# A change to a kernel

A Trainium2 kernel in raw Bass. Each change is traced through the code before it is run; then its result is given, and at the end why.

## The inputs

From the reference program:

~~~python
kernel_name = 'mk_gps_d2_gnn_r32_a1f4c3'
~~~

The reference program's inputs, by name, type and shape:

~~~text
x: float32 [3125, 256]
src: int32 [53125]
dst: int32 [53125]
L0_gnn_eps_down: float32 []
L0_gnn_W1_down: float32 [256, 64]
L0_gnn_lng_down: float32 [64]
L0_gnn_lnb_down: float32 [64]
L0_gnn_W2_down: float32 [64, 256]
L0_gnn_eps_up: float32 []
L0_gnn_W1_up: float32 [256, 64]
L0_gnn_lng_up: float32 [64]
L0_gnn_lnb_up: float32 [64]
L0_gnn_W2_up: float32 [64, 256]
L0_gnn_ln1_g: float32 [256]
L0_gnn_ln1_b: float32 [256]
L0_gnn_ln2_g: float32 [256]
L0_gnn_ln2_b: float32 [256]
L0_gnn_dir_emb: float32 [2, 256]
L0_mix_Wqkv: float32 [768, 256]
L0_mix_ln1_g: float32 [256]
L0_mix_ln1_b: float32 [256]
L0_mix_W1: float32 [256, 256]
L0_mix_b1: float32 [256]
L0_mix_W2: float32 [256, 256]
L0_mix_b2: float32 [256]
L0_mix_ln2_g: float32 [256]
L0_mix_ln2_b: float32 [256]
L0_ffn_gamma: float32 [256]
L0_ffn_beta: float32 [256]
L0_ffn_Wr: float32 [256, 8]
L0_ffn_br: float32 [8]
L0_ffn_W1: float32 [8, 256, 512]
L0_ffn_b1: float32 [8, 512]
L0_ffn_W2: float32 [8, 512, 256]
L0_ffn_b2: float32 [8, 256]
L1_gnn_W1: float32 [256, 256]
L1_gnn_b1: float32 [256]
L1_gnn_W2: float32 [256, 256]
L1_gnn_att_src: float32 [256]
L1_gnn_att_dst: float32 [256]
L1_gnn_b2: float32 [256]
L1_mix_Wq: float32 [256, 256]
L1_mix_Wkv: float32 [512, 256]
L1_mix_Wproj: float32 [256, 256]
L1_mix_bproj: float32 [256]
L1_ffn_gate_w: float32 [256, 16]
L1_ffn_gate_b: float32 [16]
L1_ffn_w1: float32 [16, 256, 512]
L1_ffn_w2: float32 [16, 256, 512]
L1_ffn_w3: float32 [16, 512, 256]
~~~

## The kernel

This version passes the check below. Parts that the changes do not touch are left out, as marked.

~~~python
from contextlib import ExitStack
import concourse.bass as bass
from concourse import mybir
F32 = mybir.dt.float32
F32R = mybir.dt.float32r
BF16 = mybir.dt.bfloat16
F16 = mybir.dt.float16
I32 = mybir.dt.int32
ALU = mybir.AluOpType
ACT = mybir.ActivationFunctionType
AX = mybir.AxisListType
NODES = 3125
EDGES = 53125
C = 256
KC = C // 128
ROWS = 125
TILES = NODES // ROWS
GROUP = 5
GROUPS = TILES // GROUP
# ... lines 20 to 34 left out
START = 4
# ... lines 36 to 42 left out
def rows_dma(eng, out, in_, sem):
    eng.dma_start(out[0:DMA_ROWS], in_[0:DMA_ROWS]).then_inc(sem, 16)
    eng.dma_start(out[DMA_ROWS:ROWS], in_[DMA_ROWS:ROWS]).then_inc(sem, 16)
# ... lines 46 to 58 left out
        for sem in self.sems[self.stage % 2][:count]:
# ... lines 60 to 65 left out
    def sb(self, name, shape, dt=F32):
        return self.stack.enter_context(self.nc.sbuf_tensor(f"{self.stage}_{name}", list(shape), dt))
    def ps(self, name, shape=(128, 512), dt=F32):
        return self.stack.enter_context(self.nc.psum_tensor(f"{self.stage}_{name}", list(shape), dt))
    def sem(self, name):
        assert name not in self.signals
        self.signals[name] = self.unused.pop(0)
        return self.signals[name]
    def block(self, **how):
        return self.stack.enter_context(self.nc.Block(**how))
def carry(eng, tick):
    eng.nop().then_inc(tick, 1)
def layer_norm_stats(dve, nc, src, stats, mv, var_eps, n):
# ... lines 79 to 81 left out
    for u in range(n):
        nc.vector.bn_aggr(mv[:, u, :], stats[:, u, :])
    dve.drain()
    return nc.vector.tensor_scalar(var_eps[:], mv[:, :, 1], LN_EPS, None, ALU.add)
def layer_norm_affine(dve, nc, src, out, mv, std, rstd, std_ready, value, gain, shift):
    for u in range(GROUP):
        nc.vector.scalar_tensor_tensor(out(u), src(u), mv[:, u, 0:1], gain, ALU.subtract, ALU.mult)
# ... lines 89 to 92 left out
        last = nc.vector.scalar_tensor_tensor(out(u), out(u), rstd[:, u:u + 1], shift, ALU.mult, ALU.add)
# ... lines 94 to 106 left out
def transpose_group(nc, K, rows, banks):
    for k in range(KC):
        for u in range(GROUP):
            out = banks[k][:, u * ROWS:(u + 1) * ROWS] if u < 4 else banks[2][:, k * ROWS:(k + 1) * ROWS]
            last = nc.tensor.transpose(out, rows[:, u, k * 128:(k + 1) * 128], K.ident_f[0:ROWS, 0:ROWS])
    return last
# ... lines 113 to 116 left out
        last = nc.scalar.activation(dst[:, k, 4 * ROWS:GROWS], banks[2][:, k * ROWS:(k + 1) * ROWS], fn, **more)
# ... lines 118 to 139 left out
def after_first(eng, body):
    with eng.Fori(0, GROUPS // 2) as i:
# ... lines 142 to 163 left out
def pair_rows(K, sp, g, sem):
    tiles = slice(g * GROUP, (g + 1) * GROUP)
    view = K.pair[0:2 * NODES].rearrange("(n t p) c -> n p t c", n=2, p=ROWS)
    rows_dma(sp, K.XN[:, tiles, :], view[0, :, tiles, :], sem)
    rows_dma(sp, K.Y[:, tiles, :], view[1, :, tiles, :], sem)
def front(nc, K, stage, w_y, y_width, w_kv, w_q, y_scale, x_from=None, x_landed=None, next_sems=0, edges=None):
    with ExitStack() as st:
# ... lines 171 to 174 left out
        stats, mv = m.sb("stats", (ROWS, GROUP, 6)), m.sb("mv", (ROWS, GROUP, 2))
# ... lines 176 to 182 left out
        ps_t = [m.ps(f"ps_t{i}") for i in range(3)]
# ... lines 184 to 189 left out
        t_done, xt_ready, y_done, y_used, kv_done, kv_read, kv_exp, key_ready, key_used = (
            m.sem(n) for n in ("t_done", "xt_ready", "y_done", "y_used", "kv_done", "kv_read", "kv_exp",
# ... lines 192 to 200 left out
        def _(sp):
            def rows(g):
# ... lines 203 to 205 left out
                if x_from is not None:
                    rows_dma(sp, K.X[:, tiles, :],
# ... lines 208 to 223 left out
            for g in range(2, GROUPS):
                rows(g)
            if x_from is None:
                sp.wait_ge(var_ready, 1 + START)
                for n, group in enumerate((1, 2, 3)):
                    sp.wait_ge(x_added, group * 2 + START)
                    rows_dma(sp, K.tiles_in[n], K.adj[n:n + 1].rearrange("t p n -> (t p) n"), tile_in[n])
# ... lines 231 to 236 left out
        def _(dve):
# ... lines 238 to 245 left out
            def statistics(g, b):
# ... lines 247 to 255 left out
                layer_norm_stats(dve, nc, lambda u: K.X[:, g * GROUP + u, :], stats, mv, var_eps,
                                 GROUP).then_inc(var_ready, 1)
            def normalise(g, b):
# ... lines 259 to 261 left out
                dve.wait_ge(t_done, g + START)
                if edges is not None:
                    dve.wait_ge(xn_saved, g + START)
                for u in range(GROUP):
                    last = nc.vector.tensor_scalar(xn[:, u, :], K.X[:, g * GROUP + u, :], mv[:, u, 0:1],
# ... lines 267 to 275 left out
            def group(g, b, then):
# ... lines 277 to 313 left out
                if isinstance(g, int) and g == GROUPS - 1:
# ... lines 315 to 320 left out
            if edges is None:
                overlapped(dve, GROUPS, (statistics, normalise), group)
            else:
                statistics(0, 0)
                normalise(0, 0)
                for g in range(GROUPS - 1):
                    group(g, g % 2, lambda k: (statistics, normalise)[k](g + 1, (g + 1) % 2))
                group(GROUPS - 1, 0, lambda k: None)
        @block.gpsimd
        def _(pool):
# ... lines 331 to 340 left out
            if edges is not None:
                edges.numbers()
                for g in range(GROUPS):
                    save(g)
                    if g == GROUPS - 2:
                        edges.spread_spans(pool)
            else:
                for g in range(1, GROUPS):
                    add(g, g % 2)
        @block.scalar
        def _(act):
# ... lines 352 to 357 left out
            def transposed(g, b):
                act.wait_ge(t_done, g + 1 + START)
                copy_transposed(nc, xt[b], ps_t).then_inc(xt_ready, 1)
            def group(g, b, then):
# ... lines 362 to 377 left out
                for dst, fn in ((e_q, ACT.Exp), (r_q, ACT.Relu)):
                    last = copy_transposed(nc, dst, ps_t, fn)
                last.then_inc(q_read, 1)
            overlapped(act, GROUPS, (root, transposed), group)
        @block.tensor
        def _(pe):
# ... lines 384 to 392 left out
            def transposes(g, b):
                pe.wait_ge(xn_ready, g + 1 + START)
                pe.wait_ge(q_read, g + START)
                transpose_group(nc, K, xn, ps_t).then_inc(t_done, 1)
            def transposed(g, b):
                pe.wait_ge(xt_ready, g + 1 + START)
            def group(g, b, then):
# ... lines 400 to 417 left out
                for h in range(KC):
                    if h == 1:
                        key_value_sum(g, GROUP - 1)
                        if isinstance(g, int) and g == GROUPS - 1:
                            zero_bank(nc, K, acc, KC * 129, start=False).then_inc(sum_done, 1)
                    last = matmul_group(nc, ps_t, h, lambda k: wq[:, k, h * 128:(h + 1) * 128], xt[b])
                last.then_inc(q_done, 1)
            overlapped(pe, GROUPS, (transposes, transposed), group)
class MixDown:
    def __init__(self, nc, stack, D):
        def sb(name, shape):
            return stack.enter_context(nc.sbuf_tensor("md_" + name, list(shape), F32))
# ... lines 430 to 439 left out
    def load(self, sp, sem):
# ... lines 441 to 452 left out
        for n, row in enumerate((D[mix + "ln1_g"], D[mix + "ln2_g"], D[gnn + "ln1_g"])):
            sp.dma_start(self.wide[:, n, :], row.partition_broadcast(ROWS)).then_inc(sem, 16)
        sp.dma_start(self.flat[:], D[mix + "shift_rows"]).then_inc(sem, 16)
def mix_and_down(nc, K, D):
    W, N = K.md, (TILES + 1) // 2
    WIDE = 2 * ROWS
    with ExitStack() as st:
# ... lines 460 to 468 left out
        row, zr = ([m.sb(f"{n}{i}", (ROWS, 2, C)) for i in range(3)] for n in ("row", "zr"))
        den = m.sb("den", (ROWS, 2, KC, HPB))
        stats, mv = m.sb("stats", (ROWS, 2, 6)), m.sb("mv", (ROWS, 2, 2))
# ... lines 472 to 493 left out
        def _(sp):
            for i in range(EARLY):
                if i == 2:
                    sp.wait_ge(att_done, N + START)
                rows_dma(sp, K.adj_in[i], K.adj_t[i:i + 1].rearrange("t p n -> (t p) n"), first_in[i])
# ... lines 499 to 501 left out
        def _(dve):
# ... lines 503 to 507 left out
            def moments(s, n, src, which):
# ... lines 509 to 512 left out
                for u in range(n):
                    v.bn_aggr(mv[:, u, :], stats[:, u, :])
                dve.drain()
                v.tensor_scalar(neg[which][:, s % 4, 0:n], mv[:, 0:n, 0], -1.0, None, ALU.mult)
                v.tensor_scalar(var[which][:, s % 4, 0:n], mv[:, 0:n, 1], LN_EPS, None,
# ... lines 518 to 557 left out
            for s in range(-3, N + 6):
# ... lines 559 to 570 left out
                if live(s):
                    dve.wait_ge(row_done, s + 1 + START)
                    moments(s, tiles(s)[1], row[s % 3], ROW)
# ... lines 574 to 578 left out
        def _(act):
# ... lines 580 to 626 left out
            def rectified(s):
# ... lines 628 to 631 left out
                nc.scalar.activation(row[s % 3][:, 0:n, :], ps_w[0:ROWS, 0:n * C].rearrange("p (u c) -> p u c", c=C),
                                     ACT.Relu).then_inc(row_done, 1)
            def rectified(s):
# ... lines 635 to 638 left out
                nc.scalar.activation(row[s % 3][:, 0:n, :], ps_w[0:ROWS, 0:n * C].rearrange("p (u c) -> p u c", c=C),
                                     ACT.Relu).then_inc(row_done, 1)
            def rows(s):
# ... lines 642 to 644 left out
                normalise(s, zr[s % 3], row[s % 3], ROW, zr_done)
# ... lines 646 to 819 left out
class Edges:
    def __init__(self, nc, stack, banks):
        def sb(name, shape, dt=F32):
            return stack.enter_context(nc.sbuf_tensor("edges_" + name, list(shape), dt))
# ... lines 824 to 838 left out
        self.ends, self.row = sb("ends", (1, 2, WINS)), sb("row", (1, 2, WINS))
# ... lines 840 to 912 left out
    def chunks(self, dve):
        v, row, table, most = self.nc.vector, self.row, self.table, self.most_chunks
        v.tensor_scalar(row[:, 0, :], self.ends[:, 1, :], -1.0, float(CHUNK_ROWS), ALU.mult, ALU.add)
        dve.drain()
        v.tensor_scalar(row[:, 0, :], row[:, 0, :], float(CHUNKS), None, ALU.min)
        dve.drain()
        v.tensor_tensor(row[:, 1, :], self.ends[:, 0, :], row[:, 0, :], ALU.subtract)
        v.tensor_copy(table[:, 0:WINS], row[:, 0, :])
        dve.drain()
        v.tensor_reduce(most[:], row[:, 1, :], AX.X, ALU.max)
# ... lines 923 to 927 left out
def build_adjacency(nc, K, D):
    with ExitStack() as st:
# ... lines 930 to 940 left out
        ps_t = [m.ps(f"ps_t{i}", (128, 1024), BF16) for i in range(3)]
# ... lines 942 to 948 left out
        weights_in = m.sem("weights_in")
        more_ready, more_used = ([m.sem(n + str(i)) for i in range(2)] for n in ("more_ready", "more_used"))
        keyed, one_ready, win_done, win_read, t_done, t_read, stored, t_stored, tile_used = (
            m.sem(n) for n in ("keyed", "one_ready", "win_done", "win_read", "t_done", "t_read",
# ... lines 953 to 955 left out
        def _(sp):
            K.md.load(sp, weights_in)
            def store(t, b):
                sp.wait_ge(win_read, t * WPT + WPT + START)
                rows_dma(sp, K.adj[bass.ds(t, 1)].rearrange("t p n -> (t p) n"),
                         adj[b][:].rearrange("p t d -> p (t d)"), stored)
            def store_turned(t, b):
                sp.wait_ge(t_read, t + 1 + START)
                rows_dma(sp, K.adj_t[bass.ds(t, 1)].rearrange("t p n -> (t p) n"), adj_t[b][:], t_stored)
# ... lines 965 to 984 left out
            sp.wait_ge(weights_in, K.md.LOADS * 16 + START)
# ... lines 986 to 1022 left out
        def _(act):
# ... lines 1024 to 1043 left out
            def turned_copy(t, b, n):
                if n == 0:
                    act.wait_ge(t_done, t * 2 + 1 + START)
                    act.wait_ge(turn_used, t + 1 + START)
                nc.scalar.activation(
                    adj_t[b][:, n * 8 * ROWS:(n + 1) * 8 * ROWS].rearrange("p (u s) -> p u s", s=ROWS),
                    ps_t[n][0:ROWS, 0:8 * 128].rearrange("p (u s) -> p u s", s=128)[:, :, 0:ROWS],
# ... lines 1051 to 1055 left out
            def last_copy(t, b):
                act.wait_ge(t_done, t * 2 + 2 + START)
                nc.scalar.activation(adj_t[b][:, 24 * ROWS:NODES], ps_t[0][0:ROWS, 0:ROWS], ACT.Copy).then_inc(t_read, 1)
# ... lines 1059 to 1081 left out
        def _(pe):
# ... lines 1083 to 1104 left out
            def turn(t, b):
                pe.wait_ge(win_read, t * WPT + WPT + START)
                pe.wait_ge(t_read, t + START)
                for s in range(24):
                    last = nc.tensor.transpose(ps_t[s // 8][0:ROWS, (s % 8) * 128:(s % 8) * 128 + ROWS],
                                               adj[b][:, s, :], K.ident_b[0:ROWS, 0:ROWS])
                last.then_inc(t_done, 1)
# ... lines 1112 to 1117 left out
            def turn_last(t, b):
                pe.wait_ge(turned, t * 3 + 1 + START)
                nc.tensor.transpose(ps_t[0][0:ROWS, 0:ROWS], adj[b][:, 24, :],
                                    K.ident_b[0:ROWS, 0:ROWS]).then_inc(t_done, 1)
# ... lines 1122 to 1138 left out
def load_tiles(sp, buffers, source, arrived, used, loaded=False):
    def load(t, c):
        rows_dma(sp, buffers[c], source[bass.ds(t, 1)].rearrange("t p n -> (t p) n"), arrived[c])
# ... lines 1142 to 1160 left out
        def sb(name, shape):
            return stack.enter_context(nc.sbuf_tensor("gu_" + name, list(shape), F32))
# ... lines 1163 to 1177 left out
def gin_up(nc, K):
# ... lines 1179 to 1181 left out
    with ExitStack() as st:
# ... lines 1183 to 1196 left out
        def _(sp):
            def load(t):
                rows_dma(sp, adj_t[t % RING], K.adj_t[t:t + 1].rearrange("t p n -> (t p) n"), arrived[t % RING])
# ... lines 1200 to 1247 left out
        def _(dve):
# ... lines 1249 to 1251 left out
            for t in range(TILES):
# ... lines 1253 to 1263 left out
                if 14 <= t < 14 + 2 * GROUPS:
# ... lines 1265 to 1300 left out
class Slots:
    def __init__(self, nc, m, K, X, banks, hots):
        self.nc, self.K, self.X = nc, K, X
# ... lines 1304 to 1324 left out
        nc, X, L0 = self.nc, self.X, self.X.layer == 0
# ... lines 1326 to 1335 left out
    def count(self, pe):
        nc, K, X = self.nc, self.K, self.X
# ... lines 1338 to 1351 left out
        two_by_two(pe, GROUPS, place)
        zero_bank(nc, K, self.ps_r, 2 * S, start=False).then_inc(self.rows_found, 1)
    def find(self, dve):
        nc, K, X, L0 = self.nc, self.K, self.X, self.X.layer == 0
# ... lines 1356 to 1440 left out
        with dve.Fori(1, GROUPS // 2) as i:
            hots(i * 2, 0, i)
            hots(i * 2 + 1, 1, i)
        hots(GROUPS - 1, 0, GROUPS // 2)
        dve.wait_ge(self.rows_found, 1 + START)
        at, empty, to, from_ = (place_f[:, i, :] for i in range(4))
# ... lines 1447 to 1463 left out
def settle(nc, K, D, X):
    W, E, N = K.gu, X.n, (TILES + 1) // 2
    WIDE = 2 * ROWS
    with ExitStack() as st:
        m = Memory(nc, st, "settle", K.banks)
        wr, bias = m.sb("wr", (128, KC, E)), m.sb("bias", (ROWS, E))
        hid, row, zr, z = ([m.sb(f"{n}{i}", (ROWS, 2, w)) for i in range(3)]
                           for n, w in (("hid", 64), ("row", C), ("zr", C), ("z", C)))
# ... lines 1472 to 1475 left out
        mv = m.sb("mv", (ROWS, 4, 3, 2, 2))
# ... lines 1477 to 1483 left out
        ps_w, ps_t = ([m.ps(f"{n}{i}") for i in range(2)] for n in ("ps_w", "ps_t"))
# ... lines 1485 to 1496 left out
        w_in, weights_in, cols_in = (m.sem(n) for n in ("w_in", "weights_in", "cols_in"))
        stored = [m.sem(f"stored{i}") for i in range(3)]
        zh_done, turned, hid_t_done, w_done, w_used, zr_done, scaled, added, z_done, t_done, xt_done, l_done, l_used = (
            m.sem(n) for n in ("zh_done", "turned", "hid_t_done", "w_done", "w_used", "zr_done", "scaled", "added",
                               "z_done", "t_done", "xt_done", "l_done", "l_used"))
# ... lines 1502 to 1511 left out
        def _(sp):
# ... lines 1513 to 1516 left out
            for e in range(X.ring):
                X.load(sp, D, e, e, weights_in)
            for s in range(N):
                t, n = tiles(s)
                sp.wait_ge(z_done, s + 1 + START)
                rows_dma(sp, K.rows_dram[t:t + n].rearrange("t p c -> p t c"), z[s % 3][:, 0:n, :], stored[s % 3])
            sp.wait_ge(w_in, 32 + START)
            sp.wait_ge(cols_in, 32 + START)
            sp.wait_ge(weights_in, X.ring * X.parts * 16 + START)
# ... lines 1526 to 1528 left out
        def _(dve):
            v = nc.vector
            def moments(s, step, src, which):
# ... lines 1532 to 1535 left out
                for u in range(n):
                    last = v.bn_aggr(mv[:, step % 4, which, u, :], stats[:, u, :])
# ... lines 1538 to 1546 left out
            def rows(s, step):
# ... lines 1548 to 1551 left out
                v.tensor_tensor(row[s % 3][:, 0:n, :], ps_w[s % 2][0:ROWS, 0:n * C].rearrange("p (u c) -> p u c", c=C),
                                K.X1[:, t:t + n, :], ALU.add).then_inc(w_used, 1)
                dve.drain()
                v.tensor_scalar(row[s % 3][:, 0:n, :], row[s % 3][:, 0:n, :], 0.0, None, ALU.max)
                dve.drain()
                return moments(s, step, lambda u: row[s % 3][:, u, :], ROW)
# ... lines 1558 to 1573 left out
            def shifts(step):
# ... lines 1575 to 1584 left out
                v.scalar_tensor_tensor(shift[:, at], mv[:, at, :, :, 0], -1.0, rstd[:, at], ALU.mult,
                                       ALU.mult).then_inc(shift_ready, 1)
            v.memset(mv[:], 0.0)
# ... lines 1588 to 1618 left out
        def _(act):
# ... lines 1620 to 1633 left out
            def turned_rows(s):
                wide = tiles(s)[1] * ROWS
                act.wait_ge(t_done, s + 1 + START)
                if s >= 2:
                    act.wait_ge(l_done, s - 1 + START)
                for k in range(KC):
                    last = nc.scalar.activation(xt[s % 2][:, k, 0:wide], ps_t[s % 2][:, k * WIDE:k * WIDE + wide],
# ... lines 1641 to 1647 left out
            def rows(s, step):
                if s >= 3:
                    act.wait_ge(added, s - 2 + START)
                normalise(s, step, zr[s % 3], lambda u: row[s % 3][:, u, :], ROW, zr_done)
            def out(s, step):
                if s >= 3:
                    act.wait_ge(t_done, s - 2 + START)
# ... lines 1655 to 1657 left out
            def roots(step):
                at = step % 4
                act.wait_ge(mv_ready, step + 1 + START)
                nc.scalar.activation(std[:, at, OUT, :], mv[:, at, OUT, :, 1], ACT.Sqrt, bias=guards[:, 1:2],
                                     scale=1.0 + LN_EPS)
                nc.scalar.activation(std[:, at, HID:OUT, :], mv[:, at, HID:OUT, :, 1], ACT.Sqrt,
# ... lines 1664 to 1679 left out
                if live(s - 7):
                    out(s - 7, s)
            act.wait_ge(gap_ready, 1 + START)
            nc.scalar.activation(grown[:], gap[:], ACT.Exp).then_inc(grown_ready, 1)
        @block.gpsimd
        def _(pool):
            p = nc.gpsimd
            p.memset(guards[:, 0:1], LN_EPS)
            p.memset(guards[:, 1:2], LN_EPS * LN_EPS).then_inc(guards_made, 1)
            def gain(s):
                n = tiles(s)[1]
                pool.wait_ge(zr_done, s + 1 + START)
                p.tensor_tensor(zr[s % 3][:, 0:n, :], zr[s % 3][:, 0:n, :],
                                W.wide[:, 0, :].unsqueeze(1).broadcast_to([ROWS, n, C]), ALU.mult).then_inc(scaled, 1)
            def add(s):
                t, n = tiles(s)
                pool.wait_ge(scaled, s + 1 + START)
                p.tensor_tensor(K.X[:, t:t + n, :], K.X[:, t:t + n, :], zr[s % 3][:, 0:n, :], ALU.add).then_inc(added, 1)
            for s in range(N + 9):
                if live(s - 5):
                    gain(s - 5)
                    add(s - 5)
                if s == 8:
                    slots.number(pool)
                    K.banks.arm(pool, EXPERTS_SEMS)
        @block.tensor
        def _(pe):
            def turn(s):
                pe.wait_ge(zh_done, s + 1 + START)
                if s >= 1:
                    pe.wait_ge(hid_t_done, s + START)
                for u in range(tiles(s)[1]):
                    last = nc.tensor.transpose(ps_h[0:64, u * ROWS:(u + 1) * ROWS], zh[s % 2][:, u, :],
                                               K.ident_f[0:ROWS, 0:ROWS])
                last.then_inc(turned, 1)
            def rows(s):
                t, n = tiles(s)
                pe.wait_ge(hid_t_done, s + 1 + START)
                if s >= 2:
                    pe.wait_ge(w_used, s - 1 + START)
                for u in range(n):
                    last = nc.tensor.matmul(ps_w[s % 2][0:ROWS, u * C:(u + 1) * C],
                                            hid_t[s % 2][:, u * ROWS:(u + 1) * ROWS], W.w2[:], start=True, stop=True)
                last.then_inc(w_done, 1)
            def turn_rows(s):
                pe.wait_ge(z_done, s + 1 + START)
                if s >= 2:
                    pe.wait_ge(xt_done, s - 1 + START)
                for k in range(KC):
                    for u in range(tiles(s)[1]):
                        last = nc.tensor.transpose(ps_t[s % 2][:, k * WIDE + u * ROWS:k * WIDE + (u + 1) * ROWS],
                                                   z[s % 3][:, u, k * 128:(k + 1) * 128], K.ident_f[0:ROWS, 0:ROWS])
                last.then_inc(t_done, 1)
            def logits(s):
                n = tiles(s)[1]
                pe.wait_ge(xt_done, s + 1 + START)
                if s >= 2:
                    pe.wait_ge(l_used, s - 1 + START)
                for u in range(n):
                    for k in range(KC):
                        last = nc.tensor.matmul(ps_l[s % 2][0:ROWS, u * E:(u + 1) * E],
                                                xt[s % 2][:, k, u * ROWS:(u + 1) * ROWS], wr[:, k, :],
                                                start=(k == 0), stop=(k == KC - 1))
                last.then_inc(l_done, 1)
            pe.wait_ge(w_in, 32 + START)
            for s in range(N + 9):
                if live(s - 2):
                    rows(s - 2)
                if live(s - 8):
                    logits(s - 8)
                if live(s - 1):
                    turn(s - 1)
                if live(s - 7):
                    turn_rows(s - 7)
            slots.count(pe)
def route(nc, K, D, X, sums):
    E = X.n
    with ExitStack() as st:
        m = Memory(nc, st, "route1", K.banks)
        wr = m.sb("wr", (128, KC, E))
# ... lines 1760 to 1766 stand in the diff
        at_f = m.sb("at_f", (ROWS, TILES, 8))
        gap, grown, denom = (m.sb(n, (ROWS, TILES)) for n in ("gap", "grown", "denom"))
        ps_t = [m.ps(f"ps_t{i}") for i in range(3)]
        ps_l = [m.ps(f"ps_l{i}") for i in range(2)]
        slots = Slots(nc, m, K, X, [m.ps(n) for n in ("ps_p", "ps_s", "ps_r")], hot_buffers(m, X))
        pick, gate = slots.pick, slots.gate
        w_in, var_ready, std_ready, row_ready, saved, t_done, xt_ready, l_done, l_used, gap_ready, grown_ready = (
# ... lines 1774 to 1780 stand in the diff
            sp.dma_start(wr[:], D["L1_ffn_gate_w"].rearrange("(k p) o -> p k o", p=128)).then_inc(w_in, 16)
            sp.dma_start(bias[:], D["L1_ffn_gate_b"].partition_broadcast(ROWS)).then_inc(w_in, 16)
            def weights(e):
                X.load(sp, D, e, e, weights_in)
            shares = [X.ring * n // (GROUPS + 1) for n in range(GROUPS + 2)]
            for e in range(shares[1]):
                weights(e)
            sp.dma_start(sums[NODES:NODES + ROWS], K.X[:, 0, :]).then_inc(kept, 16)
# ... lines 1789 to 1801 stand in the diff
        @block.gpsimd
        def _(pool):
            slots.number(pool)
            K.banks.arm(pool, EXPERTS_SEMS)
        @block.vector
        def _(dve):
            v = nc.vector
            def prepare(g):
                layer_norm_stats(dve, nc, lambda u: K.X[:, g * GROUP + u, :], stats, mv, var_eps,
                                 GROUP).then_inc(var_ready, 1)
# ... lines 1812 to 1822 stand in the diff
                lo = g * GROUP
                dve.wait_ge(l_done, g + 1 + START)
                v.tensor_tensor(logit[:, lo:lo + GROUP, :],
                                ps_l[g % 2][0:ROWS, 0:GROUP * E].rearrange("p (u e) -> p u e", e=E),
                                bias[:].unsqueeze(1).broadcast_to([ROWS, GROUP, E]), ALU.add).then_inc(l_used, 1)
                dve.drain()
                for t in range(lo, lo + GROUP):
                    v.max(top[:, t, :], logit[:, t, :])
                dve.drain()
                for t in range(lo, lo + GROUP):
                    v.max_index(top_at[:, t, :], top[:, t, :], logit[:, t, :])
            prepare(0)
            prepare(1)
            dve.wait_ge(w_in, 32 + START)
            for g in range(GROUPS):
                if g + 2 < GROUPS:
                    prepare(g + 2)
                choose(g)
            v.tensor_tensor(gap[:], top[:, :, 1], top[:, :, 0], ALU.subtract).then_inc(gap_ready, 1)
            dve.drain()
            v.tensor_copy(at_f[:], top_at[:])
            dve.drain()
            for n in range(2):
                v.tensor_tensor(pick[:, :, n, :], K.number_f[0:ROWS, 0:E].unsqueeze(1).broadcast_to([ROWS, TILES, E]),
                                at_f[:, :, n:n + 1].broadcast_to([ROWS, TILES, E]), ALU.is_equal)
            dve.wait_ge(grown_ready, 1 + START)
            v.tensor_scalar(denom[:], grown[:], 1.0, None, ALU.add)
            dve.drain()
            v.reciprocal(denom[:], denom[:])
            dve.drain()
            v.tensor_copy(gate[:, :, 0], denom[:])
            v.tensor_tensor(gate[:, :, 1], grown[:], denom[:], ALU.mult)
            dve.drain()
            slots.find(dve)
        @block.scalar
        def _(act):
            def root(g):
                act.wait_ge(var_ready, g + 1 + START)
                nc.scalar.activation(std[:], var_eps[:], ACT.Sqrt).then_inc(std_ready, 1)
            def columns(g):
                act.wait_ge(t_done, g + 1 + START)
                if g >= 2:
                    act.wait_ge(l_done, g - 1 + START)
                copy_transposed(nc, xt[g % 2], ps_t).then_inc(xt_ready, 1)
            root(0)
            root(1)
            for g in range(GROUPS):
                columns(g)
                if g + 2 < GROUPS:
                    root(g + 2)
            act.wait_ge(gap_ready, 1 + START)
            nc.scalar.activation(grown[:], gap[:], ACT.Exp).then_inc(grown_ready, 1)
        @block.tensor
        def _(pe):
            pe.wait_ge(w_in, 32 + START)
# ... lines 1878 to 1884 stand in the diff
                    pe.wait_ge(l_used, g - 1 + START)
                for u in range(GROUP):
                    for k in range(KC):
                        last = nc.tensor.matmul(ps_l[g % 2][0:ROWS, u * E:(u + 1) * E],
                                                xt[g % 2][:, k, u * ROWS:(u + 1) * ROWS], wr[:, k, :],
                                                start=(k == 0), stop=(k == KC - 1))
                last.then_inc(l_done, 1)
            turn(0)
            for g in range(GROUPS):
                if g + 1 < GROUPS:
                    turn(g + 1)
                logits(g)
            slots.count(pe)
def in_steps(eng, count, first, step):
    first()
    with eng.Fori(0, count // 8 - 1) as i:
        for r in range(8):
            step(i * 8 + r, r, i)
    for r in range(8):
        step(count - 8 + r, r, count // 8 - 1)
def is_tile(t, X):
    return not isinstance(t, int) or t < X.slot_tiles
def experts(nc, K, D, X, sums, next_sems, landed_x=None):
    L0, H = X.layer == 0, X.hidden
    HB = H // 128
    with ExitStack() as st:
        m = Memory(nc, st, f"experts{X.layer}", K.banks)
        rows = [m.sb(f"rows{i}", (128, C)) for i in range(8)]
        xt = [m.sb(f"xt{i}", (128, KC, 128)) for i in range(2)]
        ups = [[m.sb(f"up{n}_{i}", (128, X.up_width)) for n in range(len(X.ups))] for i in range(2)]
        downs = [m.sb(f"down{i}", (128, X.down_width)) for i in range(2)]
        gate = [m.sb(f"gate{i}", (128, HB * 128)) for i in range(2)]
        hid = [m.sb(f"hid{i}", (128, HB * 128)) for i in range(2)]
        out = [m.sb(f"out{i}", (128, C)) for i in range(4)]
        ps_t = [m.ps(f"ps_t{i}") for i in range(2)]
        ps_h = [[m.ps(f"ps_h{n}_{i}") for n in range(len(X.ups))] for i in range(2)]
        ps_o = [m.ps(f"ps_o{i}") for i in range(2)]
        rows_in, scattered = X.rows_in, X.scattered
        weights_in = [m.sem(f"weights_in{i}") for i in range(2)]
        turned, xt_ready, h_done, h_ready, hid_ready, o_done, o_used, out_ready, out_free = (
            m.sem(n) for n in ("turned", "xt_ready", "h_done", "h_ready", "hid_ready", "o_done", "o_used", "out_ready",
                               "out_free"))
        landed, up_copied, down_copied = (m.sem(n) for n in ("landed", "up_copied", "down_copied"))
        tick = m.sem("tick")
        block = m.block(no_gpsimd_drain=True)
        def place_of(eng, t):
            return eng.value_load(K.place[:, bass.ds(t, 1)], min_val=0, max_val=X.ring - 1)
        @block.sync
        def _(sp):
            for e in range(X.ring, X.n):
                end = sp.value_load(K.ends[:, e - X.ring:e - X.ring + 1], min_val=0, max_val=X.slot_tiles)
                sp.wait_ge(up_copied, end + START)
                carry(sp, tick)
                sp.wait_ge(down_copied, end + START)
                carry(sp, tick)
                X.load(sp, D, e, e - X.ring, weights_in[e % 2])
                if e > X.ring:
                    sp.wait_ge(weights_in[(e - 1) % 2], ((e - 1 - X.ring) // 2 + 1) * X.parts * 16 + START)
                    sp.nop().then_inc(landed, 1)
            if X.n > X.ring:
                sp.wait_ge(weights_in[(X.n - 1) % 2], (X.n - X.ring) // 2 * X.parts * 16 + START)
                sp.nop().then_inc(landed, 1)
            if landed_x is not None:
                for b in range(4):
                    sp.wait_ge(scattered[b], X.slot_tiles // 4 * 16)
                pair_rows(K, sp, 0, landed_x)
        @block.gpsimd
        def _(pool):
            table = K.rows_dram.rearrange("t p c -> (t p) c")
            def gather(t):
                if t >= 8:
                    pool.wait_ge(turned, t - 7 + START)
                    carry(pool, tick)
                nc.gpsimd.indirect_dma_start(
                    out=rows[t % 8][:], out_offset=None, in_=table,
                    in_offset=bass.IndirectOffsetOnAxis(ap=K.slot_src[:, t:t + 1], axis=0)).then_inc(rows_in[t % 8], 16)
            def scatter(t):
                pool.wait_ge(out_ready, t + 1 + START)
                carry(pool, tick)
                nc.gpsimd.indirect_dma_start(
# ... lines 1965 to 1980 left out
        def _(pe):
            def turn(t, r, i):
                pe.wait_ge(rows_in[r % 8], (i + r // 8 + 1) * 16)
                for k in range(KC):
                    last = nc.tensor.transpose(ps_t[r % 2][:, k * 128:(k + 1) * 128], rows[r % 8][:, k * 128:(k + 1) * 128],
# ... lines 1986 to 2020 left out
        def _(act):
            def move(t, r):
                if not L0:
                    act.wait_ge(turned, t + 1 + START)
                    nc.scalar.activation(xt[r % 2][:].rearrange("p k s -> p (k s)"), ps_t[r % 2][:, 0:C],
# ... lines 2026 to 2064 left out
        def _(dve):
# ... lines 2066 to 2098 left out
            def move(t, r):
                if L0:
                    dve.wait_ge(turned, t + 1 + START)
                    for k in range(KC):
                        last = nc.vector.tensor_scalar(xt[r % 2][:, k, :], ps_t[r % 2][:, k * 128:(k + 1) * 128],
# ... lines 2104 to 2122 left out
def middle(nc, K, D):
    half = 13
    PIECES = 5
    with ExitStack() as st:
# ... lines 2127 to 2133 left out
        att, row = ([m.sb(f"{n}{i}", (ROWS, C)) for i in range(2)] for n in ("att", "row"))
# ... lines 2135 to 2145 left out
        row_ready, row_turned, xt_ready, y_done, y_used, src_done, src_read, wide_ready = (
            m.sem(n) for n in ("row_ready", "row_turned", "xt_ready", "y_done", "y_used", "src_done", "src_read",
# ... lines 2148 to 2155 left out
        def _(sp):
# ... lines 2157 to 2159 left out
            rows_dma(sp, K.tiles_in[3], K.adj[3:4].rearrange("t p n -> (t p) n"), arrived[3])
# ... lines 2161 to 2163 left out
            for t in range(4, TILES):
                sp.wait_ge(widened, (t - 3) * PIECES + START)
                rows_dma(sp, K.tiles_in[t % 4], K.adj[t:t + 1].rearrange("t p n -> (t p) n"), arrived[t % 4])
            for c in range(4):
                last = max(t for t in range(TILES) if t % 4 == c)
                sp.wait_ge(widened, (last + 1) * PIECES + START)
                rows_dma(sp, K.cnt[c], K.adj_t[c:c + 1].rearrange("t p n -> (t p) n"), count_in[c])
# ... lines 2171 to 2211 left out
        def _(pe):
# ... lines 2213 to 2237 left out
            def turn_row(t):
                pe.wait_ge(row_ready, t + 1 + START)
                if t >= 1:
                    pe.wait_ge(xt_ready, t + START)
                for k in range(KC):
                    last = nc.tensor.transpose(ps_xt[:, k * ROWS:(k + 1) * ROWS], row[t % 2][:, k * 128:(k + 1) * 128],
# ... lines 2244 to 2284 left out
        def _(dve):
# ... lines 2286 to 2318 left out
            for i in range(TILES + 2):
# ... lines 2320 to 2339 left out
                if live(n):
                    if n >= 2:
                        dve.wait_ge(row_turned, n - 1 + START)
                    v.tensor_scalar(row[n % 2][:], acc[:], 0.0, None, ALU.max).then_inc(row_ready, 1)
# ... lines 2344 to 2347 left out
                if 1 <= i <= GROUPS:
# ... lines 2349 to 2352 left out
def gat(nc, K, D):
    quads = [(a, min(a + 4, TILES)) for a in range(0, TILES, 4)]
    NQ = len(quads)
    with ExitStack() as st:
# ... lines 2357 to 2365 left out
        ps_t = [m.ps(f"ps_t{i}") for i in range(4)]
        ps_o = [m.ps(f"ps_o{i}") for i in range(2)]
        arrived = [m.sem(f"in{i}") for i in range(4)]
        b_in, scored, first_exp, exped, weighed, t_done, t_read, o_done, o_used = (
            m.sem(n) for n in ("b_in", "scored", "first_exp", "exped", "weighed", "t_done",
# ... lines 2371 to 2474 left out
        def _(act):
            def exponentials(t, b):
                act.wait_ge(scored, t + 1 + START)
                if not isinstance(t, int) or t >= 2:
                    act.wait_ge(t_done, (t - 1) * NQ + START)
# ... lines 2480 to 2483 left out
            def move(t):
                for n, (a, z) in enumerate(quads):
                    act.wait_ge(t_done, t * NQ + n + 1 + START)
                    nc.scalar.activation(prob_t[:, a * ROWS:z * ROWS], ps_t[n % 4][0:ROWS, 0:(z - a) * ROWS],
# ... lines 2488 to 2500 left out
        def _(pe):
            def tile(t, b, i):
                pe.wait_ge(weighed, t + 1 + START)
                for n, (a, z) in enumerate(quads):
                    pe.wait_ge(t_read, t * NQ + max(n - 3, 0) + START)
                    for s in range(a, z):
                        last = nc.tensor.transpose(ps_t[n % 4][0:ROWS, (s - a) * ROWS:(s - a + 1) * ROWS],
                                                   prob[b][:, s * ROWS:(s + 1) * ROWS], K.ident_f[0:ROWS, 0:ROWS])
                    last.then_inc(t_done, 1)
# ... lines 2510 to 2519 left out
def program(nc, D, result):
    X0, X1 = Experts(0), Experts(1)
    slots = 128 * max(X0.slot_tiles, X1.slot_tiles)
    K = Kept()
    K.D = D
    K.adj = nc.dram_tensor("adjacency", (TILES, ROWS, TILES * ROWS), BF16).ap()
    K.adj_t = nc.dram_tensor("adjacency_t", (TILES, ROWS, NODES), BF16).ap()
    K.rows_dram = nc.dram_tensor("expert_rows", (TILES, ROWS, C), F32).ap()
    K.pair = nc.dram_tensor("pair", (2 * NODES + 128, C), F32).ap()
    K.banks = Banks(nc)
    for n, X in enumerate((X0, X1)):
        X.rows_in, X.scattered = K.banks.zero[12 * n:12 * n + 8], K.banks.zero[12 * n + 8:12 * n + 12]
    with ExitStack() as all_:
        def sb(stack, name, shape, dt=F32):
            return stack.enter_context(nc.sbuf_tensor(name, list(shape), dt))
        K.X = sb(all_, "X", (ROWS, TILES, C))
        K.ident_f, K.ident_b = sb(all_, "ident_f", (128, 128)), sb(all_, "ident_b", (128, 128), BF16)
        K.number_row, K.number_f = sb(all_, "number_row", (128, 128), F16), sb(all_, "number_f", (128, 128))
        K.zeros, K.ones = sb(all_, "zeros", (1, 512)), sb(all_, "ones", (128, 128))
        K.DEG, K.DINV, K.AT_DST = (sb(all_, n, (ROWS, TILES)) for n in ("DEG", "DINV", "AT_DST"))
        K.slot_gate = sb(all_, "slot_gate", (128, slots // 128))
        K.slot_src, K.slot_dst = (sb(all_, n, (128, slots // 128), I32) for n in ("slot_src", "slot_dst"))
        K.place, K.loads, K.ends = (sb(all_, n, (1, 64), I32) for n in ("place", "loads", "ends"))
        K.kv = sb(all_, "kv", (128, KC, KVW))
        constants(nc, K)
        K.ffn_cols = sb(all_, "ffn_cols", (128, 2, KC))
# ... lines 2546 to 2628 left out
~~~

## The check

Each version is built for the chip and then run in the instruction-level simulator with its race detector on. The run must end, and the outputs must be finite and agree with the reference within bounds. A version can fail by a data race, a semaphore race, a deadlock, NaN or inf, wrong values, a read of memory that it has not written, or a refusal by the build. The simulator fills memory that was never written with NaN and refuses most reads of bytes that still belong to an earlier tile.

## Change 1, to the kernel above

~~~diff
--- before.py
+++ after.py
@@ -1760,7 +1760,7 @@
         bias = m.sb("bias", (ROWS, E))
         stats, mv = m.sb("stats", (ROWS, GROUP, 6)), m.sb("mv", (ROWS, GROUP, 2))
         var_eps, std, rstd = (m.sb(n, (ROWS, GROUP)) for n in ("var_eps", "std", "rstd"))
-        row = [m.sb(f"row{i}", (ROWS, GROUP, C)) for i in range(2)]
+        row = [m.sb(f"row{i}", (ROWS, GROUP, C)) for i in range(4)]
         xt = [m.sb(f"xt{i}", (128, KC, GROWS)) for i in range(2)]
         logit = m.sb("logit", (ROWS, TILES, E))
         top, top_at = m.sb("top", (ROWS, TILES, 8)), m.sb("top_at", (ROWS, TILES, 8), mybir.dt.uint32)
@@ -1774,7 +1774,6 @@
             m.sem(n) for n in ("w_in", "var_ready", "std_ready", "row_ready", "saved", "t_done", "xt_ready",
                                "l_done", "l_used", "gap_ready", "grown_ready"))
         weights_in, kept = m.sem("weights_in"), m.sem("kept")
-        tick = m.sem("tick")
         block = m.block()
         @block.sync
         def _(sp):
@@ -1789,13 +1788,12 @@
             sp.dma_start(sums[NODES + ROWS:NODES + 128], K.X[0:128 - ROWS, 0, :]).then_inc(kept, 16)
             for g in range(GROUPS):
                 tiles = slice(g * GROUP, (g + 1) * GROUP)
+                sp.wait_ge(row_ready, g + 1 + START)
+                rows_dma(sp, K.rows_dram[g * GROUP:(g + 1) * GROUP].rearrange("t p c -> p t c"), row[g % 4], saved)
                 rows_dma(sp, sums[0:NODES].rearrange("(t p) c -> p t c", p=ROWS)[:, tiles, :], K.X[:, tiles, :], kept)
-                sp.wait_ge(row_ready, g + 1 + START)
-                rows_dma(sp, K.rows_dram[g * GROUP:(g + 1) * GROUP].rearrange("t p c -> p t c"), row[g % 2], saved)
                 for e in range(shares[g + 1], shares[g + 2]):
                     weights(e)
-                sp.wait_ge(saved, g * 32 + 32 + START)
-                carry(sp, tick)
+            sp.wait_ge(saved, GROUPS * 32 + START)
             sp.wait_ge(w_in, 32 + START)
             sp.wait_ge(weights_in, X.ring * X.parts * 16 + START)
             sp.wait_ge(kept, 32 + GROUPS * 32 + START)
@@ -1812,11 +1810,11 @@
                 dve.wait_ge(std_ready, g + 1 + START)
                 v.reciprocal(rstd[:], std[:])
                 dve.drain()
-                if g >= 2:
-                    dve.wait_ge(t_done, g - 1 + START)
-                    dve.wait_ge(saved, (g - 1) * 32 + START)
+                if g >= 4:
+                    dve.wait_ge(t_done, g - 3 + START)
+                    dve.wait_ge(saved, (g - 3) * 32 + START)
                 for u in range(GROUP):
-                    last = v.tensor_scalar(row[g % 2][:, u, :], K.X[:, g * GROUP + u, :], mv[:, u, 0:1],
+                    last = v.tensor_scalar(row[g % 4][:, u, :], K.X[:, g * GROUP + u, :], mv[:, u, 0:1],
                                            rstd[:, u:u + 1], ALU.subtract, ALU.mult)
                 last.then_inc(row_ready, 1)
             def choose(g):
@@ -1878,7 +1876,7 @@
             def turn(g):
                 pe.wait_ge(row_ready, g + 1 + START)
                 pe.wait_ge(xt_ready, g + START)
-                transpose_group(nc, K, row[g % 2], ps_t).then_inc(t_done, 1)
+                transpose_group(nc, K, row[g % 4], ps_t).then_inc(t_done, 1)
             def logits(g):
                 pe.wait_ge(xt_ready, g + 1 + START)
                 if g >= 2:
~~~

### Trace

1. The hunks, in order.
 - `row` goes from `range(2)` to `range(4)`, each (125, 5, 256) F32.
 - `tick` and its `carry(sp, tick)` leave `route`.
 - In the sync loop, `sp.wait_ge(row_ready, ...)` and the store to `K.rows_dram` from `row[g % 4]` now precede the `K.X` to `sums` copy. The wait on `saved` for each group becomes one wait of `GROUPS * 32 + START` after the loop.
 - In the vector normalise part, the guard becomes `g >= 4`, with `t_done, g - 3 + START` and `saved, (g - 3) * 32 + START`. The write goes to `row[g % 4]`.
 - In the tensor block, `transpose_group` reads `row[g % 4]`.

2. Constants: TILES = 3125 / 125 = 25, GROUPS = 25 / 5 = 5, START = 4. One slot of `row` takes 5 * 256 * 4 = 5120 bytes per partition, so two more slots add 10240 bytes. The weight ring and the `Slots` buffers are in omitted lines, so no total can be formed. Nothing printed shows an overflow.

3. Slot indices. The writer uses `g % 4`: groups 0 to 4 take slots 0, 1, 2, 3, 0. The PE reader and the sync store use the same index. Does any reader still use `g % 2` for `row`? The printed uses are these three. `xt[g % 2]` and `ps_l[g % 2]` are separate rings and keep their waits. Every slot is written before `row_ready` reaches g + 5, which both readers await.

4. PE side of the reuse. Only g = 4 meets the guard, and it waits `t_done >= 1 + 4 = 5`. `t_done` gets one increment per `transpose_group`, so 5 means turn(0) is complete. That turn is the PE's read of slot 0. PE matmuls complete in program order by the Trainium skill's TensorE page, so the last transpose's increment covers the whole group. This half is closed.

5. Could the vector engine now deadlock or overwrite shared statistics? For g = 2 and 3 no wait on `t_done` or `saved` remains. `stats`, `mv` and `rstd` are reused on the vector queue with the drains unchanged, and the old waits came after the statistics of the group anyway. `std` for group g+1 is written by `root` only after `var_ready` for g+1, which follows the reciprocal of group g. Scalar order is root(0), root(1), columns(0), root(2), columns(1), root(3), columns(2), root(4). The vector block asks for prepare(2), choose(0), prepare(3), choose(1), prepare(4), choose(2). Choose(1) needs logits(1), which needs columns(1), turn(1) and row group 1, all available. No cycle appears.

6. Sync order and the `sums` copy. The copy reads `K.X` and adds to `kept`; it now waits for `row_ready` first. No printed line of `route` writes `K.X`, so moving the copy changes no data. Two single copies and 5 groups of two give 32 + 160 = 192 on `kept`, and the final wait asks for 32 + 160 + 4. This total is exact.

7. Final count of `saved`. `rows_dma` issues two DMAs of 16 each, so 32 per group and 160 in all. The wait after the loop is 160 + 4 = 164, the full amount. The rows in `K.rows_dram` have therefore landed before the block ends and before the experts gather them. That end wait is unambiguous.

8. The remaining wait is `dve.wait_ge(saved, (g - 3) * 32 + START)` at g = 4, which is 36. Which increments can bring `saved` from 4 to 36? In the old code, sync waited `g * 32 + 32 + START` before going to the next group, so while the vector engine waited for 36 or 68, only one group's two stores were outstanding past the last proven total. Each threshold then named exactly one set of DMAs.

9. In the new code, run sync by hand.
 - g = 0: `row_ready >= 5`, two stores from slot 0, two copies, some weight loads.
 - g = 1: `row_ready >= 6`, two stores from slot 1, with no wait on `saved`.
 - g = 2: `row_ready >= 7`, two stores from slot 2.
 - g = 3: `row_ready >= 8`, two stores from slot 3.
 Prepare(3) is issued before choose(1), and prepare(4) after it. Hence all four groups' stores, eight DMAs, can be outstanding when the vector engine reaches the wait for 36.

10. Does the shared sync queue make group 0 finish first? The Trainium skill's DMA page says that completion is not FIFO per issuing engine. Each DMA posts increments from several SDMA engines as their shares land. It warns that with two DMAs in flight on one semaphore, the later one's early increments can fill the count meant for the earlier. `DMA_ROWS` is in an omitted line, so the split is not known, but even equal shares leave the two groups unordered.

11. Example: some SDMA engines post their increments for group 0's and group 1's stores while another has not finished its share of group 0, so `saved` reaches 4 + 32 = 36 with part of group 0's store still reading slot 0. The vector wait is met and `v.tensor_scalar(row[0], ...)` overwrites rows that DMA has yet to read. Could another wait order it? `t_done >= 5` proves only the PE's read. `l_done` in choose(1) proves PE work again. Nothing on the path back to the vector engine includes a completion of the group 0 store.

12. Removing `carry` and `tick`: its only printed uses in `route` are the deleted ones, and `experts` allocates its own `tick`. No undefined name results. The later waits in sync are on full totals, so they need no carried order.

13. Weighing. Indices, totals and PE reuse hold. The fault is the g = 4 wait on `saved` at 36, which increments of groups 0 to 3 can satisfy in different mixtures. That ambiguity follows from the program order on every run. The overwrite of slot 0 under a live DMA read is its consequence and depends on timing. The forecast is that the detector reports the semaphore first, with a data race on `row[0]` as the second possibility and lack of space as a remote one.

Verdict before the run: it fails with a semaphore race (chance of passing: 6 in 100).

### Result

The version failed with a semaphore race.

~~~text
SemaphoreRace: DVE (I-14542) waits for semaphore $163 signal163 >= 36, which can be met by SP (I-14321) (incremented it to 20), SP (I-14322) (incremented it to 36) and also by SP (I-14348) (incremented it to 116), SP (I-14349) (incremented it to 132): on hardware the wait may pass after either.
~~~

## Why change 1 failed

Another version passed the same check. Against the failing version:

~~~diff
--- before.py
+++ after.py
@@ -1773,7 +1773,7 @@
         w_in, var_ready, std_ready, row_ready, saved, t_done, xt_ready, l_done, l_used, gap_ready, grown_ready = (
             m.sem(n) for n in ("w_in", "var_ready", "std_ready", "row_ready", "saved", "t_done", "xt_ready",
                                "l_done", "l_used", "gap_ready", "grown_ready"))
-        weights_in, kept = m.sem("weights_in"), m.sem("kept")
+        weights_in, kept, first_saved = m.sem("weights_in"), m.sem("kept"), m.sem("first_saved")
         block = m.block()
         @block.sync
         def _(sp):
@@ -1789,11 +1789,13 @@
             for g in range(GROUPS):
                 tiles = slice(g * GROUP, (g + 1) * GROUP)
                 sp.wait_ge(row_ready, g + 1 + START)
-                rows_dma(sp, K.rows_dram[g * GROUP:(g + 1) * GROUP].rearrange("t p c -> p t c"), row[g % 4], saved)
+                rows_dma(sp, K.rows_dram[g * GROUP:(g + 1) * GROUP].rearrange("t p c -> p t c"), row[g % 4],
+                         saved if g else first_saved)
                 rows_dma(sp, sums[0:NODES].rearrange("(t p) c -> p t c", p=ROWS)[:, tiles, :], K.X[:, tiles, :], kept)
                 for e in range(shares[g + 1], shares[g + 2]):
                     weights(e)
-            sp.wait_ge(saved, GROUPS * 32 + START)
+            sp.wait_ge(first_saved, 32 + START)
+            sp.wait_ge(saved, (GROUPS - 1) * 32 + START)
             sp.wait_ge(w_in, 32 + START)
             sp.wait_ge(weights_in, X.ring * X.parts * 16 + START)
             sp.wait_ge(kept, 32 + GROUPS * 32 + START)
@@ -1812,7 +1814,7 @@
                 dve.drain()
                 if g >= 4:
                     dve.wait_ge(t_done, g - 3 + START)
-                    dve.wait_ge(saved, (g - 3) * 32 + START)
+                    dve.wait_ge(first_saved, 32 + START)
                 for u in range(GROUP):
                     last = v.tensor_scalar(row[g % 4][:, u, :], K.X[:, g * GROUP + u, :], mv[:, u, 0:1],
                                            rstd[:, u:u + 1], ALU.subtract, ALU.mult)
~~~

`dve.wait_ge(saved, (g - 3) * 32 + START)` is reached once, at g = 4, and asks for 36. The change removed `sp.wait_ge(saved, g * 32 + 32 + START)` and `carry(sp, tick)` from the loop, so sync issues the stores of groups 0 to 3 on `saved` with no completion between them. Group 0 counts 20 and 36; group 3 counts 116 and 132, since 4 + 4 * 32 = 132. The message names exactly these increments. Group 4's store cannot yet be issued, as it awaits `row_ready`.

The deciding rule, in the message and on the Trainium skill's DMA page, is that a partial count over several DMAs in flight does not say which have landed.

In the earlier passing kernel the same kind of wait was protected by sync waiting out each group before issuing the next.

The repair gives group 0 its own semaphore: `saved if g else first_saved` and `dve.wait_ge(first_saved, 32 + START)`. Only two DMAs raise it and 36 is their full total. `saved` now has only the final full wait, `(GROUPS - 1) * 32 + START`. This is a cure.

A chip could be harmed: by that page, later DMAs' engine completions can fill the count, and `row[0]` would be overwritten while group 0's store still reads it, leaving wrong rows in `K.rows_dram` (not run).

The trace in hindsight. The forecast was right. Steps 9 and 10 decided it: up to eight stores share `saved`, completion is not FIFO, and the wait for 36 can pass on a mixture. The message agrees, with group 3 at 116 and 132.

Step 8 is false where it says the vector engine "waited for 36 or 68": with `(g - 1) * 32 + START` for g = 2, 3 and 4 the old thresholds were 36, 68 and 100. Its argument holds for 100 too.

Step 2 left the space sum open, and step 10 left the `DMA_ROWS` split open. The passing version keeps all four `row` slots, so space is settled. The overwrite of `row[0]` named in steps 11 and 13 follows from the same wait, and the passing version does not have it.

To carry over. When a change lets a DMA ring run deeper by removing the issuer's wait per group, check whether any remaining wait asks for less than the full count of the DMAs that may then be in flight on that semaphore.
